# Attention core with a PSUM bank shared by one head's scores and the transposed row maxima: the tensor engine's waits on the maxima copies, at start-up and in the final pass

A Trainium2 kernel in raw Bass, reviewed for correctness before it was run.

## The reference

~~~python
import numpy as np
import jax
import jax.numpy as jnp
def _softmax(x, axis=-1):
    return jax.nn.softmax(x, axis=axis)
def _gelu(x):
    return jax.nn.gelu(x, approximate=True)
def _silu(x):
    return jax.nn.silu(x)
def _sigmoid(x):
    return jax.nn.sigmoid(x)
def _layernorm(x, axis=-1, eps=1e-05):
    m = jnp.mean(x, axis=axis, keepdims=True)
    v = jnp.var(x, axis=axis, keepdims=True)
    return (x - m) / jnp.sqrt(v + eps)
def _scatter_add(tgt, idx, src, axis=0):
    return tgt.at[idx].add(src)
def _segment_sum(src, seg, n):
    return jax.ops.segment_sum(src, seg, n)
kernel_name = 'mk_seq_postln_d1_jaxref_r8_77414c'
def setup_inputs(seed: int=0):
    np.random.seed(seed)
    _w = jnp.asarray
    def _L0_attn_setup():
        import math
        import jax, jax.numpy as jnp
        import numpy as np
        EMBED_DIM = 128
        NUM_HEADS = 16
        HEAD_DIM = EMBED_DIM // NUM_HEADS
        def _xavier(key, fan_in, fan_out):
            lim = math.sqrt(6.0 / (fan_in + fan_out))
            return jax.random.uniform(key, (fan_out, fan_in), jnp.float32, -lim, lim)
        key = jax.random.key(seed)
        kx, kq, kk, kv, ko = jax.random.split(key, 5)
        B, L = (4, 256)
        x = jax.random.normal(kx, (B, L, EMBED_DIM), jnp.float32)
        return {'x': x, 'wq': _xavier(kq, EMBED_DIM, EMBED_DIM), 'bq': jnp.zeros((EMBED_DIM,), jnp.float32), 'wk': _xavier(kk, EMBED_DIM, EMBED_DIM), 'bk': jnp.zeros((EMBED_DIM,), jnp.float32), 'wv': _xavier(kv, EMBED_DIM, EMBED_DIM), 'bv': jnp.zeros((EMBED_DIM,), jnp.float32), 'wo': _xavier(ko, EMBED_DIM, EMBED_DIM), 'bo': jnp.zeros((EMBED_DIM,), jnp.float32)}
    _L0_attn_in = _L0_attn_setup()
    def _L0_ffn_setup():
        import jax, jax.numpy as jnp
        import numpy as np
        D_IN, D_HID = (128, 512)
        def _ternary(key, shape):
            return jax.random.randint(key, shape, -1, 2).astype(jnp.float32)
        def _tlin(x, w, s):
            return jnp.einsum('bsi,oi->bso', x, w) * s
        key = jax.random.key(seed)
        ks = jax.random.split(key, 12)
        inv = lambda fan: 1.0 / np.sqrt(fan).astype(np.float32)
        return {'x': jax.random.normal(ks[0], (4, 256, D_IN), dtype=jnp.float32), 'w1_w': _ternary(ks[1], (D_HID, D_IN)), 'w1_s': jax.random.uniform(ks[2], (D_HID,), dtype=jnp.float32) * inv(D_IN), 'w2_w': _ternary(ks[3], (D_HID, D_IN)), 'w2_s': jax.random.uniform(ks[4], (D_HID,), dtype=jnp.float32) * inv(D_IN), 'h1_w': _ternary(ks[5], (D_HID, D_HID)), 'h1_s': jax.random.uniform(ks[6], (D_HID,), dtype=jnp.float32) * inv(D_HID), 'h2_w': _ternary(ks[7], (D_HID, D_HID)), 'h2_s': jax.random.uniform(ks[8], (D_HID,), dtype=jnp.float32) * inv(D_HID), 'w3_w': _ternary(ks[9], (D_IN, D_HID)), 'w3_s': jax.random.uniform(ks[10], (D_IN,), dtype=jnp.float32) * inv(D_HID)}
    _L0_ffn_in = _L0_ffn_setup()
    _d = {'L0_attn_x': _L0_attn_in['x'], 'L0_attn_wq': _L0_attn_in['wq'], 'L0_attn_bq': _L0_attn_in['bq'], 'L0_attn_wk': _L0_attn_in['wk'], 'L0_attn_bk': _L0_attn_in['bk'], 'L0_attn_wv': _L0_attn_in['wv'], 'L0_attn_bv': _L0_attn_in['bv'], 'L0_attn_wo': _L0_attn_in['wo'], 'L0_attn_bo': _L0_attn_in['bo'], 'L0_ffn_w1_w': _L0_ffn_in['w1_w'], 'L0_ffn_w1_s': _L0_ffn_in['w1_s'], 'L0_ffn_w2_w': _L0_ffn_in['w2_w'], 'L0_ffn_w2_s': _L0_ffn_in['w2_s'], 'L0_ffn_h1_w': _L0_ffn_in['h1_w'], 'L0_ffn_h1_s': _L0_ffn_in['h1_s'], 'L0_ffn_h2_w': _L0_ffn_in['h2_w'], 'L0_ffn_h2_s': _L0_ffn_in['h2_s'], 'L0_ffn_w3_w': _L0_ffn_in['w3_w'], 'L0_ffn_w3_s': _L0_ffn_in['w3_s']}
    _x0 = _d['L0_attn_x']
    _d['L0_attn_x'] = jax.random.normal(jax.random.fold_in(jax.random.key(seed), 1), (2, 1024, 128), dtype=_x0.dtype)
    del _x0
    return _d
def reference(L0_attn_x, L0_attn_wq, L0_attn_bq, L0_attn_wk, L0_attn_bk, L0_attn_wv, L0_attn_bv, L0_attn_wo, L0_attn_bo, L0_ffn_w1_w, L0_ffn_w1_s, L0_ffn_w2_w, L0_ffn_w2_s, L0_ffn_h1_w, L0_ffn_h1_s, L0_ffn_h2_w, L0_ffn_h2_s, L0_ffn_w3_w, L0_ffn_w3_s):
    def _L0_attn_ref(x, wq, bq, wk, bk, wv, bv, wo, bo):
        import math
        import jax, jax.numpy as jnp
        import numpy as np
        EMBED_DIM = 128
        NUM_HEADS = 16
        HEAD_DIM = EMBED_DIM // NUM_HEADS
        def _xavier(key, fan_in, fan_out):
            lim = math.sqrt(6.0 / (fan_in + fan_out))
            return jax.random.uniform(key, (fan_out, fan_in), jnp.float32, -lim, lim)
        B, L, D = x.shape
        H, Dh = (NUM_HEADS, HEAD_DIM)
        def proj(w, b):
            return (jnp.einsum('bld,ed->ble', x, w) + b).reshape(B, L, H, Dh).transpose(0, 2, 1, 3)
        q, k, v = (proj(wq, bq), proj(wk, bk), proj(wv, bv))
        scale = 1.0 / math.sqrt(H)
        scores = jnp.einsum('bhqd,bhkd->bhqk', q, k) * scale
        attn = jax.nn.softmax(scores, axis=-1)
        out = jnp.einsum('bhqk,bhkd->bhqd', attn, v)
        out = out.transpose(0, 2, 1, 3).reshape(B, L, D)
        return jnp.einsum('bld,ed->ble', out, wo) + bo
    def _L0_ffn_ref(x, w1_w, w1_s, w2_w, w2_s, h1_w, h1_s, h2_w, h2_s, w3_w, w3_s):
        import jax, jax.numpy as jnp
        import numpy as np
        D_IN, D_HID = (128, 512)
        def _ternary(key, shape):
            return jax.random.randint(key, shape, -1, 2).astype(jnp.float32)
        def _tlin(x, w, s):
            return jnp.einsum('bsi,oi->bso', x, w) * s
        h = jax.nn.silu(_tlin(x, w1_w, w1_s)) * _tlin(x, w2_w, w2_s)
        h = jax.nn.gelu(_tlin(h, h1_w, h1_s), approximate=False)
        h = jax.nn.gelu(_tlin(h, h2_w, h2_s), approximate=False)
        return _tlin(h, w3_w, w3_s)
    x = L0_attn_x
    x = _layernorm(x + _L0_attn_ref(x, L0_attn_wq, L0_attn_bq, L0_attn_wk, L0_attn_bk, L0_attn_wv, L0_attn_bv, L0_attn_wo, L0_attn_bo), axis=-1)
    x = _layernorm(x + _L0_ffn_ref(x, L0_ffn_w1_w, L0_ffn_w1_s, L0_ffn_w2_w, L0_ffn_w2_s, L0_ffn_h1_w, L0_ffn_h1_s, L0_ffn_h2_w, L0_ffn_h2_s, L0_ffn_w3_w, L0_ffn_w3_s), axis=-1)
    return x
_drawn_inputs = setup_inputs
def setup_inputs(seed=0):
    import zlib
    import numpy as np
    out = dict(_drawn_inputs(seed))
    spreads = {'L0_attn_bq': (0.0, 0.8),
     'L0_attn_bk': (0.0, 0.8),
     'L0_attn_bv': (0.0, 0.1),
     'L0_attn_bo': (0.0, 0.1)}
    factors = {'L0_ffn_w1_w': 8.0,
     'L0_ffn_w1_s': 8.0,
     'L0_ffn_w2_w': 8.0,
     'L0_ffn_w2_s': 8.0,
     'L0_ffn_h1_w': 8.0,
     'L0_ffn_h1_s': 8.0,
     'L0_ffn_h2_w': 8.0,
     'L0_ffn_h2_s': 8.0,
     'L0_ffn_w3_w': 8.0,
     'L0_ffn_w3_s': 8.0}
    for name, (base, spread) in spreads.items():
        noise = np.random.default_rng([zlib.crc32(name.encode()), seed]).standard_normal(out[name].shape)
        drawn = base * np.exp(spread * noise) if base else spread * noise
        out[name] = jnp.asarray(drawn.astype(out[name].dtype))
    for name, factor in factors.items():
        out[name] = (out[name] * factor).astype(out[name].dtype)
    return out
~~~

## The kernel before

This version deadlocked:

~~~text
DeadlockException: Deadlock detected!
simulate(): machine quiescent with 56 timeline(s) still parked — deadlock:
  core 0 I-1179: parked on SemWait { wait: SyncWait { sync_type: semaphore, id: 138, ant_name: Some("scores"), wait_mode: sem_ge_imm, wait_value: Some(511), wait_reg: None }, receive_overhead_ns: 8 }
  core 0 I-1181: parked on DeviceAcquire { device: Engine { engine: Activation, component: WAIT_STAGE }, role: OTHER, parts: DeviceParts { mask: 65535, mode: 0 } }
  core 0 I-1183: parked on DeviceAcquire { device: Engine { engine: Activation, component: WAIT_STAGE }, role: OTHER, parts: DeviceParts { mask: 65535, mode: 0 } }
  core 0 I-1185: parked on DeviceAcquire { device: Engine { engine: Activation, component: WAIT_STAGE }, role: OTHER, parts: DeviceParts { mask: 65535, mode: 0 } }
  core 0 I-1534: parked on SemWait { wait: SyncWait { sync_type: semaphore, id: 160, ant_name: Some("var_ready"), wait_mode: sem_ge_imm, wait_value: Some(1), wait_reg: None }, receive_overhead_ns: 35 }
  core 0 I-1536: parked on DeviceAcquire { device: Engine { engine: Pool, component: WAIT_STAGE }, role: OTHER, parts: DeviceParts { mask: 65535, mode: 0 } }
  core 0 I-1538: parked on DeviceAcquire { device: Engine { engine: Pool, component: WAIT_STAGE }, role: OTHER, parts: DeviceParts { mask: 65535, mode: 0 } }
  core 0 I-1540: parked on DeviceAcquire { device: Engine { engine: Pool, component: WAIT_STAGE }, role: OTHER, parts: DeviceParts { mask: 65535, mode: 0 } }
[cut]
~~~

~~~python
from contextlib import ExitStack
import concourse.bass as bass
from concourse import mybir
ALU = mybir.AluOpType
ACT = mybir.ActivationFunctionType
AX = mybir.AxisListType
F32 = mybir.dt.float32
BF16 = mybir.dt.bfloat16
P = 128
B, L, D = 2, 1024, 128
H, DH = 16, 8
HID = 512
TOK = B * L
SCALE = 1.0 / H ** 0.5
EPS = 1e-5
C = 512
NC_ = TOK // C
HG = 4
NG = H // HG
G_ALL = B * NG
QC = L // C
U_ALL = G_ALL * QC
KT = L // P
PARTS = 3
ROWS = DH * PARTS * PARTS
MROWS = ROWS + PARTS
QT = C // P
TURNS = HG * QT
LEAD = 7
TSTEP = 5
PER = 4
STEPS = PER * KT
ITERS = U_ALL // PER
LOAD_INC = [16 * 2 * PARTS, 16 * PARTS]
STORE_INC = 16 * PARTS
MROW_INC = 16
MT = HID // P
TILES = C // P
ST_BANK = [0, 1, 7, 1]
MAX_BANK, PV_BANK, T_BANK = 2, 6, 7
JOB_BANKS = [0, 1, 6, 7]
GATE_BANK, WO_BANK, X1T_BANK, GELU_BANK, W3_BANK = 0, 4, 6, 4, 0
PIECES = [(0, 0, 4), (1, 0, 4), (2, 0, 4), (3, 0, 3), (3, 3, 4)]
JOBS = [("k", 0), ("k", 1), ("q", 0), ("q", 1), ("k", 2), ("k", 3), ("q", 2), ("q", 3)]
def build(nc, xT, x, wqT, wkT, wvT, woT, bq, bk, bv, bo, w1T, w2T, h1T, h2T, w3T,
          w1s, w2s, h1s, h2s, w3s, k_dram, q_dram, den_dram, out):
    with ExitStack() as ctx:
        def sb(name, shape, dt=F32):
            return ctx.enter_context(nc.sbuf_tensor(name, shape, dt))
        def sem(name):
            return ctx.enter_context(nc.semaphore(name))
        xT_sb = sb("xT_sb", [P, TOK])
        xres = sb("xres", [P, TOK // P, D])
        wq_sb, wk_sb, wv_sb = (sb(f"w{n}_sb", [P, D]) for n in "qkv")
        wo_sb = sb("wo_sb", [P, NG, D])
        w1_sb, w2_sb = sb("w1_sb", [P, HID]), sb("w2_sb", [P, HID])
        h1_sb, h2_sb = sb("h1_sb", [P, MT, HID]), sb("h2_sb", [P, MT, HID])
        w3_sb = sb("w3_sb", [P, MT, D])
        bq_sb, bk_sb = sb("bq_sb", [P, 1]), sb("bk_sb", [P, 1])
        bv_bc, bo_bc, s3_bc = (sb(n, [P, D]) for n in ("bv_bc", "bo_bc", "s3_bc"))
        s_sb = {n: sb(f"{n}_sb", [P, MT]) for n in ("w1s", "w2s", "h1s", "h2s")}
        ident, ident_bf = sb("ident", [P, P]), sb("ident_bf", [P, P], BF16)
        qk = sb("qk", [P, 4 * HG * L], BF16)
        qx = qk[:, 0:2 * HG * L].rearrange("p (s c h t) -> p s c h t", s=2, c=QC, h=HG)
        kx = qk[:, 2 * HG * L:4 * HG * L].rearrange("p (s h t) -> p s h t", s=2, h=HG)
        attn = sb("attn", [P, U_ALL, C])
        hid = [qk[:, :].bitcast(F32).rearrange("p (m t) -> p m t", m=MT),
               attn[:, :, :].rearrange("p u c -> p (u c)").rearrange("p (m t) -> p m t", m=MT)]
        proj = sb("proj", [P, len(JOBS), C])
        prt = sb("prt", [P, 2 * PARTS * TOK], BF16)
        part = {n: prt[:, a * PARTS * TOK:(a + 1) * PARTS * TOK].rearrange("p (i t) -> p i t", i=PARTS)
                for a, n in enumerate("qk")}
        later = prt[:, :].bitcast(F32)
        den = [proj[:, :, :], later[:, 0:8 * C].rearrange("p (u c) -> p u c", c=C)]
        x1T = later[:, 8 * C:12 * C]
        den_c = [sb(f"den_c{n}", [P, 16 * k]) for n, k in enumerate((8, 6, 1, 1))]
        v_sb = sb("v_sb", [P, G_ALL, KT, HG * DH])
        v_pad = sb("v_pad", [P, 2, KT, HG, 32])
        probs = sb("probs", [P, 2, HG, C])
        negmax = sb("negmax", [P, 2, TURNS])
        zeros = sb("zeros", [P, TURNS])
        mrest = sb("mrest", [P, TURNS])
        mpart = sb("mpart", [P, 2, P // TURNS, TURNS], BF16)
        mT = sb("mT", [P, 2, P], BF16)
        x1 = sb("x1", [P, TOK // P, D])
        gate = sb("gate", [P, 2, C])
        z = sb("z", [P, 2, TILES, D])
        stats, mv = sb("stats", [P, TILES, 6]), sb("mv", [P, 2, TILES, 2])
        veps, rstd, power = sb("veps", [P, TILES]), sb("rstd", [P, 2, TILES]), sb("power", [P, TILES])
        ps = ctx.enter_context(nc.psum_tensor("ps", [P, 8, C], F32))
        ps_t = ps[:, T_BANK, :].bitcast(BF16)[:, 0:P]
        in_x = [sem(f"in_x{c}") for c in range(NC_)]
        in_k, in_q, in_v, in_b = sem("in_k"), sem("in_q"), sem("in_v"), sem("in_b")
        in_mid = sem("in_mid")
        in_ffn = sem("in_ffn")
        ones_set = sem("ones_set")
        ident_ready = sem("ident_ready")
        job_done = sem("job_done")
        v_proj = sem("v_proj")
        proj_ready = sem("proj_ready")
        split_act = sem("split_act")
        split_dve = sem("split_dve")
        split_pool = sem("split_pool")
        v_ready = sem("v_ready")
        k_out = [sem(f"k_out{b}") for b in range(B)]
        q_out = [sem(f"q_out{c}") for c in range(NC_)]
        rows_in = [[sem(f"rows_in{s}{c}") for c in range(QC)] for s in range(2)]
        v_staged = sem("v_staged")
        max_scores = sem("max_scores")
        max_taken = sem("max_taken")
        msplit_step = sem("msplit_step")
        max_split = sem("max_split")
        max_turned = sem("max_turned")
        max_copied = sem("max_copied")
        mrow_in = [sem(f"mrow_in{s}") for s in range(2)]
        scores = sem("scores")
        exp_done = sem("exp_done")
        pv_done = sem("pv_done")
        unit_out = sem("unit_out")
        den_set = [sem(f"den_set{b}") for b in range(B)]
        DEN = [(0, 0, 8), (1, 0, 6), (1, 6, 7), (1, 7, 8)]
        den_in = [sem(f"den_in{n}") for n in range(len(DEN))]
        den_ready = sem("den_ready")
        den_out = sem("den_out")
        den_back = [sem(f"den_back{n}") for n in range(len(DEN))]
        xres_ready = sem("xres_ready")
        w3_ready = sem("w3_ready")
        chunk_normed = sem("chunk_normed")
        wo_done = sem("wo_done")
        z_ready = sem("z_ready")
        stats_ready = sem("stats_ready")
        var_ready = sem("var_ready")
        pow_step = sem("pow_step")
        rstd_ready = sem("rstd_ready")
        x1_ready = sem("x1_ready")
        x1_turned = sem("x1_turned")
        x1T_ready = sem("x1T_ready")
        gate_mm = sem("gate_mm")
        act_tile = sem("act_tile")
        h0_ready = sem("h0_ready")
        gelu_mm = sem("gelu_mm")
        w3_done = sem("w3_done")
        out_ready = sem("out_ready")
        out_in = sem("out_in")
        block = ctx.enter_context(nc.Block())
        @block.sync
        def _(sp):
            xT_c = xT.rearrange("p (c t) -> c p t", c=NC_)
            sp.dma_start(xT_sb[:, 0:C], xT_c[0]).then_inc(in_x[0], 16)
            sp.dma_start(xT_sb[:, C:2 * C], xT_c[1]).then_inc(in_x[1], 16)
            sp.dma_start(bk_sb[:], bk).then_inc(in_b, 16)
            sp.dma_start(bq_sb[:], bq).then_inc(in_b, 16)
            sp.dma_start(wv_sb[:], wvT).then_inc(in_v, 16)
            for c in range(2, NC_):
                sp.dma_start(xT_sb[:, c * C:(c + 1) * C], xT_c[c]).then_inc(in_x[c], 16)
            sp.dma_start(bv_bc[:], bv.partition_broadcast(P)).then_inc(in_v, 16)
            def store_k(b):
                for i in range(PARTS):
                    sp.dma_start(k_dram[i, :, b * NG:(b + 1) * NG].rearrange("d g h t -> (g h) d t"),
                                 part["k"][:, i, b * L:(b + 1) * L]).then_inc(k_out[b], 16)
            def store_q(c):
                b, qc = c // QC, c % QC
                for i in range(PARTS):
                    sp.dma_start(q_dram[i, :, qc, b * NG:(b + 1) * NG].rearrange("d g h t -> (g h) d t"),
                                 part["q"][:, i, c * C:(c + 1) * C]).then_inc(q_out[c], 16)
            def load_k(g, slot):
                for j in range(PARTS):
                    r = slice(DH * PARTS * j, DH * PARTS * (j + 1))
                    src = k_dram[j, :, bass.ds(g, 1)].rearrange("d o h t -> o d (h t)")
                    sp.dma_start(kx[r, slot].rearrange("r h t -> r (h t)"),
                                 src.broadcast_to([PARTS, DH, HG * L])).then_inc(rows_in[slot][0], 16)
            def load_q(g, slot, qc):
                for j in range(PARTS):
                    r = slice(DH * PARTS * j, DH * PARTS * (j + 1))
                    sp.dma_start(qx[r, slot, qc].rearrange("r h t -> r (h t)"),
                                 q_dram[:, :, qc, bass.ds(g, 1)].rearrange("i d o h t -> (i d) (o h t)"))\
                      .then_inc(rows_in[slot][qc], 16)
            def load_rows(g, slot):
                load_k(g, slot)
                load_q(g, slot, 0)
                load_q(g, slot, 1)
            def load_max(i, w):
                slot, qc = w // QC % 2, w % QC
                sp.wait_ge(max_copied, i * PER + w + 1)
                sp.dma_start(qx[ROWS:MROWS, slot, qc, :, :].rearrange("i h t -> i (h t)"),
                             mT[0:PARTS * TURNS, w % 2, :]).then_inc(mrow_in[w % 2], 16)
            sp.wait_ge(ones_set, 1)
            sp.wait_ge(split_dve, 2 * 3)
            store_k(0)
            sp.wait_ge(split_dve, 3 * 3)
            store_q(0)
            sp.wait_ge(k_out[0], STORE_INC)
            load_k(0, 0)
            sp.wait_ge(split_dve, 4 * 3)
            sp.wait_ge(q_out[0], STORE_INC)
            load_q(0, 0, 0)
            store_q(1)
            sp.wait_ge(q_out[1], STORE_INC)
            load_q(0, 0, 1)
            load_rows(1, 1)
            load_max(0, 0)
            sp.wait_ge(split_pool, 2 * 3)
            store_k(1)
            for c in range(QC):
                sp.wait_ge(split_pool, (3 + c) * 3)
                store_q(QC + c)
            sp.wait_ge(k_out[1], STORE_INC)
            for c in (2, 3):
                sp.wait_ge(q_out[c], STORE_INC)
            def units(i, last):
                load_max(i, 1)
                load_max(i, 2)
                if not last:
                    sp.wait_ge(scores, i * (STEPS * HG) + STEPS * HG // 2)
                    load_rows(i * 2 + 2, 0)
                load_max(i, 3)
                if not last:
                    load_max(i, 4)
                    sp.wait_ge(scores, i * (STEPS * HG) + STEPS * HG)
                    load_rows(i * 2 + 3, 1)
            with sp.Fori(0, ITERS - 1) as i:
                units(i, False)
            sp.dma_start(xres[:], x.rearrange("(t p) d -> p t d", p=P)).then_inc(in_mid, 16)
            sp.dma_start(bo_bc[:], bo.partition_broadcast(P)).then_inc(in_mid, 16)
            sp.wait_ge(ones_set, 2)
            for j in range(HG):
                sp.dma_start(wo_sb[32 * j:32 * j + DH, :, :],
                             woT.rearrange("(g j d) e -> j d g e", g=NG, j=HG)[j]).then_inc(in_mid, 16)
            for n, dst, src in ((in_ffn, w1_sb[:], w1T), (in_ffn, w2_sb[:], w2T),
                                (in_ffn, h1_sb[:], h1T.rearrange("(k p) o -> p k o", p=P)),
                                (in_ffn, h2_sb[:], h2T.rearrange("(k p) o -> p k o", p=P)),
                                (in_ffn, w3_sb[:], w3T.rearrange("(k p) o -> p k o", p=P)),
                                (in_ffn, s3_bc[:], w3s.partition_broadcast(P)),
                                (in_ffn, s_sb["w1s"][:], w1s), (in_ffn, s_sb["w2s"][:], w2s),
                                (in_ffn, s_sb["h1s"][:], h1s), (in_ffn, s_sb["h2s"][:], h2s)):
                sp.dma_start(dst, src).then_inc(n, 16)
            units(ITERS - 1, True)
            def gather(n):
                b, u0, u1 = DEN[n]
                sp.wait_ge(unit_out, b * 8 + u1)
                for j in range(HG):
                    row = attn[32 * j + DH:32 * j + DH + 1, b * 8 + u0:b * 8 + u1, :]
                    sp.dma_start(den_c[n][32 * j:32 * j + 32, :],
                                 row.rearrange("o u c -> o (u c)").rearrange("o (x y) -> o x y", x=32))\
                      .then_inc(den_in[n], 16)
            def spread(n):
                b, u0, u1 = DEN[n]
                sp.wait_ge(den_ready, n + 1)
                dram = den_dram[:, (b * 8 + u0) * C:(b * 8 + u1) * C]
                sp.dma_start(dram.rearrange("j (x y) -> j x y", x=32), den_c[n][:, :]).then_inc(den_out, 16)
                sp.wait_ge(den_out, 16 * n + 16)
                sp.wait_ge(den_set[b], 1)
                for j in range(HG):
                    sp.dma_start(den[b][32 * j:32 * j + DH, u0:u1, :].rearrange("p u c -> p (u c)"),
                                 dram[j].partition_broadcast(DH)).then_inc(den_back[n], 16)
            gather(0)
            spread(0)
            gather(1)
            spread(1)
            gather(2)
            gather(3)
            spread(2)
            spread(3)
            out_t = out.rearrange("(t p) d -> p t d", p=P)
            for n, (c, t0, t1) in enumerate(PIECES):
                sp.wait_ge(out_ready, n + 1)
                at = slice(c * TILES + t0, c * TILES + t1)
                sp.dma_start(out_t[:, at, :], xres[:, at, :]).then_inc(out_in, 16)
            sp.wait_ge(out_in, 16 * len(PIECES))
        @block.scalar
        def _(act):
            act.dma_start(wk_sb[:], wkT).then_inc(in_k, 16)
            act.dma_start(wq_sb[:], wqT).then_inc(in_q, 16)
            act.wait_ge(in_b, 32)
            for n, (name, c) in enumerate(JOBS):
                act.wait_ge(job_done, n + 1)
                nc.scalar.activation(proj[:, n, :], ps[:, JOB_BANKS[n % 4], :], ACT.Identity,
                                     bias=(bq_sb if name == "q" else bk_sb)[:, 0:1]).then_inc(proj_ready, 1)
                act.wait_ge(proj_ready, n + 1)
                nc.scalar.activation(part[name][:, 0, c * C:(c + 1) * C], proj[:, n, :],
                                     ACT.Copy).then_inc(split_act, 1)
            def exps(i, k, heads=range(HG)):
                for h in heads:
                    act.wait_ge(scores, i * (STEPS * HG) + k * HG + h + 1)
                    nc.scalar.activation(probs[:, k % 2, h, :], ps[:, ST_BANK[h], :], ACT.Exp,
                                         scale=SCALE).then_inc(exp_done, 1)
            attn_flat = attn[:, :, :].rearrange("p u c -> p (u c)")
            def copy_max(i, w):
                act.wait_ge(max_turned, i * PER + w + 1)
                nc.scalar.activation(mT[:, w % 2, :], ps_t, ACT.Copy).then_inc(max_copied, 1)
            def units(i, last):
                for k in range(STEPS):
                    if not (last and k == STEPS - 1):
                        exps(i, k + 1, (0, 1))
                    if k % KT == KT - 1:
                        act.wait_ge(pv_done, i * STEPS + k + 1)
                        nc.scalar.activation(attn_flat[:, bass.ds(i * (PER * C) + k // KT * C, C)],
                                             ps[:, PV_BANK, :], ACT.Copy).then_inc(unit_out, 1)
                    if not (last and k == STEPS - 1):
                        exps(i, k + 1, (2, 3))
                    if k % KT == TSTEP and not (last and k // KT == PER - 1):
                        copy_max(i, k // KT + 1)
            copy_max(0, 0)
            exps(0, 0)
            with act.Fori(0, ITERS - 1) as i:
                units(i, False)
            units(ITERS - 1, True)
            act.wait_ge(in_ffn, 160)
            def copy_x1(c):
                act.wait_ge(x1_turned, c + 1)
                nc.scalar.activation(x1T[:, c * C:(c + 1) * C], ps[:, X1T_BANK + c % 2, :], ACT.Copy)\
                  .then_inc(x1T_ready, 1)
            copy_x1(0)
            for n in range(NC_ * MT):
                c, m = n // MT, n % MT
                act.wait_ge(gate_mm, n + 1)
                if n >= 2:
                    act.wait_ge(h0_ready, n - 1)
                nc.scalar.activation(gate[:, n % 2, :], ps[:, GATE_BANK + 2 * (n % 2), :], ACT.Silu,
                                     scale=s_sb["w1s"][:, m:m + 1]).then_inc(act_tile, 1)
                if m == 1 and c + 1 < NC_:
                    copy_x1(c + 1)
            for layer, scale in enumerate(("h1s", "h2s")):
                dst = hid[1 - layer]
                def chunk(c):
                    for m in range(MT):
                        act.wait_ge(gelu_mm, c * MT + layer * (NC_ * MT) + m + 1)
                        nc.scalar.activation(dst[:, m, bass.ds(c * C, C)], ps[:, GELU_BANK + m, :], ACT.Gelu,
                                             scale=s_sb[scale][:, m:m + 1]).then_inc(act_tile, 1)
                with act.Fori(0, NC_) as c:
                    chunk(c)
        @block.gpsimd
        def _(pool):
            nc.gpsimd.memset(kx[64:MROWS, :, :, :], 1.0).then_inc(ones_set, 1)
            pool.wait_ge(ones_set, 1)
            nc.gpsimd.memset(wo_sb[:], 0.0).then_inc(ones_set, 1)
            nc.gpsimd.memset(ident[:], 1.0).then_inc(ident_ready, 1)
            pool.wait_ge(ident_ready, 1)
            nc.gpsimd.affine_select(out=ident[:], in_=ident[:], compare_op=ALU.is_equal, fill=0.0, base=0,
                                    pattern=[[-1, P]], channel_multiplier=1).then_inc(ident_ready, 1)
            pool.wait_ge(ident_ready, 2)
            nc.gpsimd.tensor_copy(ident_bf[:], ident[:]).then_inc(ident_ready, 1)
            nc.gpsimd.memset(power[:], -0.5).then_inc(ones_set, 1)
            nc.gpsimd.memset(v_pad[:], 1.0).then_inc(ones_set, 1)
            nc.gpsimd.memset(mpart[:], 0.0).then_inc(ones_set, 1)
            nc.gpsimd.memset(zeros[:], 0.0).then_inc(ones_set, 1)
            pool.wait_ge(ones_set, 6)
            def stage_v(g, slot):
                nc.gpsimd.tensor_copy(
                    v_pad[:, slot, :, :, 0:DH],
                    v_sb[:, :, :, :].rearrange("p g k (h d) -> p (g k) h d", h=HG)[:, bass.ds(g * KT, KT), :, :]
                ).then_inc(v_staged, 1)
            def split(n):
                name, c = JOBS[n]
                at = slice(c * C, (c + 1) * C)
                done = 3 * (n - 4)
                pool.wait_ge(split_act, n + 1)
                nc.gpsimd.tensor_tensor(proj[:, n, :], proj[:, n, :], part[name][:, 0, at],
                                        ALU.subtract).then_inc(split_pool, 1)
                pool.wait_ge(split_pool, done + 1)
                nc.gpsimd.tensor_copy(part[name][:, 1, at], proj[:, n, :]).then_inc(split_pool, 1)
                pool.wait_ge(split_pool, done + 2)
                nc.gpsimd.tensor_tensor(part[name][:, 2, at], proj[:, n, :], part[name][:, 1, at],
                                        ALU.subtract).then_inc(split_pool, 1)
            def split_max(i, w):
                m, parts = negmax[:, w % 2, :], mpart[:, w % 2, :, :]
                done = i * (3 * PER) + 3 * w
                pool.wait_ge(max_taken, i * (PER * TURNS) + w * TURNS + TURNS)
                nc.gpsimd.tensor_tensor(parts[:, 0, :], m, zeros[:], ALU.add).then_inc(msplit_step, 1)
                pool.wait_ge(msplit_step, done + 1)
                nc.gpsimd.tensor_tensor(mrest[:], m, parts[:, 0, :], ALU.subtract).then_inc(msplit_step, 1)
                pool.wait_ge(msplit_step, done + 2)
                nc.gpsimd.tensor_tensor(parts[:, 1, :], mrest[:], zeros[:], ALU.add)\
                  .then_inc(msplit_step, 1)
                pool.wait_ge(msplit_step, done + 3)
                nc.gpsimd.tensor_tensor(parts[:, 2, :], mrest[:], parts[:, 1, :], ALU.subtract)\
                  .then_inc(max_split, 1)
            split(4)
            split(5)
            pool.wait_ge(v_ready, 2)
            stage_v(0, 0)
            stage_v(1, 1)
            split_max(0, 0)
            split(6)
            split(7)
            pool.wait_ge(v_ready, NC_)
            def units(i, last):
                split_max(i, 1)
                split_max(i, 2)
                if not last:
                    pool.wait_ge(pv_done, i * STEPS + STEPS // 2)
                    stage_v(i * 2 + 2, 0)
                split_max(i, 3)
                if not last:
                    split_max(i, 4)
                    pool.wait_ge(pv_done, i * STEPS + STEPS)
                    stage_v(i * 2 + 3, 1)
            with pool.Fori(0, ITERS - 1) as i:
                units(i, False)
            pool.wait_ge(split_dve, 4 * 3)
            pool.wait_ge(split_pool, 3 * 4)
            for stored in (*k_out, *q_out):
                pool.wait_ge(stored, STORE_INC)
            for b in range(B):
                nc.gpsimd.memset(den[b], 1.0).then_inc(den_set[b], 1)
            pool.wait_ge(in_mid, 96)
            nc.gpsimd.tensor_tensor(xres[:], xres[:], bo_bc[:, :].unsqueeze(1).broadcast_to([P, TOK // P, D]),
                                    ALU.add).then_inc(xres_ready, 1)
            pool.wait_ge(in_ffn, 160)
            nc.gpsimd.tensor_tensor(w3_sb[:], w3_sb[:], s3_bc[:, :].unsqueeze(1).broadcast_to([P, MT, D]),
                                    ALU.mult).then_inc(w3_ready, 1)
            units(ITERS - 1, True)
            for n in range(NC_ + len(PIECES)):
                pool.wait_ge(var_ready, n + 1)
                k = TILES if n < NC_ else PIECES[n - NC_][2] - PIECES[n - NC_][1]
                nc.gpsimd.tensor_scalar(veps[:, 0:k], mv[:, n % 2, 0:k, 1], EPS, None, ALU.add)\
                  .then_inc(pow_step, 1)
                pool.wait_ge(pow_step, n + 1)
                nc.gpsimd.tensor_tensor(rstd[:, n % 2, 0:k], veps[:, 0:k], power[:, 0:k], ALU.pow)\
                  .then_inc(rstd_ready, 1)
        @block.vector
        def _(dve):
            def split(n):
                name, c = JOBS[n]
                at = slice(c * C, (c + 1) * C)
                done = 3 * n
                dve.wait_ge(split_act, n + 1)
                nc.vector.tensor_tensor(proj[:, n, :], proj[:, n, :], part[name][:, 0, at],
                                        ALU.subtract).then_inc(split_dve, 1)
                dve.wait_ge(split_dve, done + 1)
                nc.vector.tensor_copy(part[name][:, 1, at], proj[:, n, :]).then_inc(split_dve, 1)
                dve.wait_ge(split_dve, done + 2)
                nc.vector.tensor_tensor(part[name][:, 2, at], proj[:, n, :], part[name][:, 1, at],
                                        ALU.subtract).then_inc(split_dve, 1)
            for n in range(4):
                split(n)
            dve.wait_ge(in_v, 32)
            for c in range(NC_):
                dve.wait_ge(v_proj, c + 1)
                b, k0 = c // (NC_ // B), (c % (NC_ // B)) * TILES
                nc.vector.tensor_tensor(
                    v_sb[:, b * NG:(b + 1) * NG, k0:k0 + TILES, :],
                    ps[:, MAX_BANK + c, :].rearrange("p (t g e) -> p g t e", t=TILES, g=NG),
                    bv_bc[:, :].rearrange("p (g e) -> p g e", g=NG).unsqueeze(2)
                    .broadcast_to([P, NG, TILES, HG * DH]),
                    ALU.add).then_inc(v_ready, 1)
            def turn(i, t):
                dve.wait_ge(max_scores, i * (PER * TURNS) + t + 1)
                if t % TURNS == 0 and t >= 2 * TURNS:
                    dve.wait_ge(max_split, i * PER + t // TURNS - 1)
                bank = MAX_BANK + 2 * (t % 2)
                nc.vector.tensor_reduce(negmax[:, t // TURNS % 2, t % TURNS:t % TURNS + 1],
                                        ps[:, bank:bank + 2, :], AX.XY, ALU.max, negate=True)\
                  .then_inc(max_taken, 1)
            for t in range(TURNS + LEAD):
                turn(0, t)
            def units(i, last):
                for k in range(STEPS):
                    for t in (TURNS + LEAD + 2 * k, TURNS + LEAD + 2 * k + 1):
                        if not (last and t >= PER * TURNS):
                            turn(i, t)
            with dve.Fori(0, ITERS - 1) as i:
                units(i, False)
            units(ITERS - 1, True)
            def invert(n):
                dve.wait_ge(den_in[n], 64)
                nc.vector.reciprocal(den_c[n][:], den_c[n][:]).then_inc(den_ready, 1)
            def norm(c):
                b, qc = c // QC, c % QC
                if c == 0:
                    dve.wait_ge(den_back[0], 64)
                if c == QC:
                    dve.wait_ge(den_back[1], 64)
                for g in range(NG):
                    u = g * QC + qc
                    if b == B - 1 and g == NG - 1:
                        dve.wait_ge(den_back[2 + qc], 64)
                    ins = nc.vector.tensor_tensor(attn[:, b * 8 + u, :], attn[:, b * 8 + u, :],
                                                  den[b][:, u, :], ALU.mult)
                ins.then_inc(chunk_normed, 1)
            def layernorm(n, psum, add, dst):
                tiles = dst.shape[1]
                zc, m = z[:, n % 2, 0:tiles], mv[:, n % 2]
                nc.vector.tensor_tensor(zc, psum.rearrange("p (t d) -> p t d", t=tiles), add, ALU.add)\
                  .then_inc(z_ready, 1)
                dve.wait_ge(z_ready, n + 1)
                for t in range(tiles):
                    ins = nc.vector.bn_stats(stats[:, t, :], zc[:, t, :])
                ins.then_inc(stats_ready, 1)
                dve.wait_ge(stats_ready, n + 1)
                for t in range(tiles):
                    ins = nc.vector.bn_aggr(m[:, t, :], stats[:, t, :])
                ins.then_inc(var_ready, 1)
                dve.wait_ge(rstd_ready, n + 1)
                for t in range(tiles):
                    ins = nc.vector.tensor_scalar(dst[:, t, :], zc[:, t, :], m[:, t, 0:1],
                                                  rstd[:, n % 2, t:t + 1], ALU.subtract, ALU.mult)
                return ins
            def gated(c):
                for m in range(MT):
                    n = c * MT + m
                    dve.wait_ge(act_tile, n + 1)
                    nc.vector.scalar_tensor_tensor(out=hid[0][:, m, c * C:(c + 1) * C],
                                                   in0=ps[:, GATE_BANK + 2 * (n % 2) + 1, :], scalar=s_sb["w2s"][:, m:m + 1],
                                                   in1=gate[:, n % 2, :], op0=ALU.mult, op1=ALU.mult)\
                      .then_inc(h0_ready, 1)
            def first(c):
                dve.wait_ge(wo_done, c + 1)
                if c == 0:
                    dve.wait_ge(xres_ready, 1)
                at = slice(c * TILES, (c + 1) * TILES)
                layernorm(c, ps[:, WO_BANK + c % 2, :], xres[:, at, :], x1[:, at, :]).then_inc(x1_ready, 1)
            invert(0)
            norm(0)
            norm(1)
            invert(1)
            invert(2)
            invert(3)
            first(0)
            dve.wait_ge(in_ffn, 160)
            for c in range(1, NC_):
                if c + 1 < NC_:
                    norm(c + 1)
                first(c)
                gated(c - 1)
            gated(NC_ - 1)
            for n, (c, t0, t1) in enumerate(PIECES):
                dve.wait_ge(w3_done, n + 1)
                at = slice(c * TILES + t0, c * TILES + t1)
                layernorm(NC_ + n, ps[:, W3_BANK + n % 4, 0:(t1 - t0) * P], x1[:, at, :], xres[:, at, :])\
                  .then_inc(out_ready, 1)
        @block.tensor
        def _(pe):
            for n, (name, c) in enumerate(JOBS):
                pe.wait_ge(in_x[c], 16)
                if n == 0:
                    pe.wait_ge(in_k, 16)
                if n == 2:
                    pe.wait_ge(in_q, 16)
                if n >= 4:
                    pe.wait_ge(proj_ready, n - 3)
                nc.tensor.matmul(ps[:, JOB_BANKS[n % 4], :], (wq_sb if name == "q" else wk_sb)[:],
                                 xT_sb[:, c * C:(c + 1) * C], start=True, stop=True).then_inc(job_done, 1)
                if n == 3:
                    pe.wait_ge(in_v, 32)
                    for c in range(NC_):
                        pe.wait_ge(in_x[c], 16)
                        for t in range(TILES):
                            ins = nc.tensor.matmul(ps[:, MAX_BANK + c, t * P:(t + 1) * P],
                                                   xT_sb[:, c * C + t * P:c * C + (t + 1) * P], wv_sb[:],
                                                   start=True, stop=True)
                        ins.then_inc(v_proj, 1)
            def turn(i, t, half):
                slot, qc, h, q = t // (QC * TURNS) % 2, t // TURNS % QC, t % TURNS // QT, t % QT
                if half == 0:
                    if t >= 2:
                        pe.wait_ge(max_taken, i * (PER * TURNS) + t - 1)
                    if t % TURNS == 0:
                        inc = LOAD_INC[qc]
                        pe.wait_ge(rows_in[slot][qc], i * inc + (t // (PER * TURNS) + 1) * inc)
                ins = nc.tensor.matmul(ps[:, MAX_BANK + 2 * (t % 2) + half, :],
                                       qx[0:ROWS, slot, qc, h, q * P:(q + 1) * P],
                                       kx[0:ROWS, slot, h, half * C:(half + 1) * C], start=True, stop=True)
                if half == 1:
                    ins.then_inc(max_scores, 1)
            def turn_max(i, w):
                pe.wait_ge(max_split, i * PER + w + 1)
                if w > 0:
                    pe.wait_ge(exp_done, i * (STEPS * HG) + ((w - 1) * KT + TSTEP + 1) * HG + 3)
                nc.tensor.transpose(ps_t, mpart[:, w % 2, :, :].rearrange("p i t -> p (i t)"), ident_bf[:])\
                  .then_inc(max_turned, 1)
            def score(i, k, h):
                w, kt = k // KT, k % KT
                slot, qc = w // QC % 2, w % QC
                if k > 0 or h == 3:
                    pe.wait_ge(exp_done, i * (STEPS * HG) + k * HG + (1 - HG, 0, 3 - HG, 2)[h])
                if h == 2 and (kt == TSTEP + 2 - KT or (kt == TSTEP + 2 and k > 0)):
                    pe.wait_ge(max_copied, i * PER + (k - TSTEP - 2) // KT + 2)
                if kt == 0 and h == 0:
                    pe.wait_ge(mrow_in[w % 2], i * (PER // 2 * MROW_INC) + (w // 2 + 1) * MROW_INC)
                nc.tensor.matmul(ps[:, ST_BANK[h], :], kx[0:MROWS, slot, h, kt * P:(kt + 1) * P],
                                 qx[0:MROWS, slot, qc, h, :], start=True, stop=True)\
                  .then_inc(scores, 1)
            def product(i, k):
                w, kt = k // KT, k % KT
                if kt == 0 and w % QC == 0:
                    pe.wait_ge(v_staged, i * (PER // QC) + w // QC + 1)
                pe.wait_ge(exp_done, i * (STEPS * HG) + k * HG + HG)
                for h in range(HG):
                    ins = nc.tensor.matmul(ps[32 * h:32 * h + 32, PV_BANK, :], v_pad[:, w // QC, kt, h, :],
                                           probs[:, k % 2, h, :], start=(kt == 0), stop=(kt == KT - 1),
                                           tile_position=(0, 32 * h))
                ins.then_inc(pv_done, 1)
            pe.wait_ge(v_ready, NC_)
            for t in range(TURNS + LEAD):
                turn(0, t, 0)
                turn(0, t, 1)
            pe.wait_ge(proj_ready, len(JOBS))
            pe.wait_ge(ident_ready, 3)
            turn_max(0, 0)
            for h in range(HG):
                score(0, 0, h)
            def units(i, last):
                for k in range(STEPS):
                    more = not (last and k == STEPS - 1)
                    t = TURNS + LEAD + 2 * k
                    end = PER * TURNS if last else 2 * PER * TURNS
                    for h in (0, 1, 2):
                        if more:
                            score(i, k + 1, h)
                    product(i, k)
                    if t < end:
                        turn(i, t, 0)
                    if more:
                        score(i, k + 1, 3)
                    if t < end:
                        turn(i, t, 1)
                    if t + 1 < end:
                        turn(i, t + 1, 0)
                        turn(i, t + 1, 1)
                    if k % KT == TSTEP and not (last and k // KT == PER - 1):
                        turn_max(i, k // KT + 1)
            with pe.Fori(0, ITERS - 1) as i:
                units(i, False)
            units(ITERS - 1, True)
            def out_proj(c):
                b, qc = c // QC, c % QC
                pe.wait_ge(chunk_normed, c + 1)
                if c == 0:
                    pe.wait_ge(in_mid, 96)
                    pe.wait_ge(unit_out, U_ALL)
                if c >= 2:
                    pe.wait_ge(z_ready, c - 1)
                for t in range(TILES):
                    for g in range(NG):
                        ins = nc.tensor.matmul(ps[:, WO_BANK + c % 2, t * P:(t + 1) * P],
                                               attn[:, b * 8 + g * QC + qc, t * P:(t + 1) * P], wo_sb[:, g, :],
                                               start=(g == 0), stop=(g == NG - 1))
                ins.then_inc(wo_done, 1)
            def turn_x1(c):
                pe.wait_ge(x1_ready, c + 1)
                if c >= 2:
                    pe.wait_ge(x1T_ready, c - 1)
                for t in range(TILES):
                    ins = nc.tensor.transpose(ps[:, X1T_BANK + c % 2, t * P:(t + 1) * P],
                                              x1[:, c * TILES + t, :], ident[:])
                ins.then_inc(x1_turned, 1)
            def gate_products(c, ms):
                pe.wait_ge(x1T_ready, c + 1)
                for m in ms:
                    n = c * MT + m
                    if n >= 2:
                        pe.wait_ge(h0_ready, n - 1)
                    for a, w in enumerate((w1_sb, w2_sb)):
                        ins = nc.tensor.matmul(ps[:, GATE_BANK + 2 * (n % 2) + a, :], w[:, m * P:(m + 1) * P],
                                               x1T[:, c * C:(c + 1) * C], start=True, stop=True)
                    ins.then_inc(gate_mm, 1)
            out_proj(0)
            out_proj(1)
            turn_x1(0)
            pe.wait_ge(in_ffn, 160)
            for c in range(NC_):
                if c + 2 < NC_:
                    out_proj(c + 2)
                gate_products(c, (0, 1))
                if c + 1 < NC_:
                    turn_x1(c + 1)
                gate_products(c, (2, 3))
            for layer, w in enumerate((h1_sb, h2_sb)):
                src = hid[layer]
                with pe.Fori(0, NC_) as c:
                    if layer == 0:
                        pe.wait_ge(h0_ready, c * MT + MT)
                    for m in range(MT):
                        pe.wait_ge(act_tile, c * MT + (layer + 1) * (NC_ * MT) + m - MT + 1)
                        for k in range(MT):
                            ins = nc.tensor.matmul(ps[:, GELU_BANK + m, :], w[:, k, m * P:(m + 1) * P],
                                                   src[:, k, bass.ds(c * C, C)],
                                                   start=(k == 0), stop=(k == MT - 1))
                        ins.then_inc(gelu_mm, 1)
            pe.wait_ge(w3_ready, 1)
            for n, (c, t0, t1) in enumerate(PIECES):
                pe.wait_ge(act_tile, (2 * NC_ + c + 1) * MT)
                if n >= 4:
                    pe.wait_ge(z_ready, NC_ + n - 3)
                for t in range(t0, t1):
                    for k in range(MT):
                        ins = nc.tensor.matmul(ps[:, W3_BANK + n % 4, (t - t0) * P:(t - t0 + 1) * P],
                                               hid[0][:, k, c * C + t * P:c * C + (t + 1) * P], w3_sb[:, k, :],
                                               start=(k == 0), stop=(k == MT - 1))
                ins.then_inc(w3_done, 1)
def kernel(L0_attn_x, L0_attn_wq, L0_attn_bq, L0_attn_wk, L0_attn_bk, L0_attn_wv, L0_attn_bv,
           L0_attn_wo, L0_attn_bo, L0_ffn_w1_w, L0_ffn_w1_s, L0_ffn_w2_w, L0_ffn_w2_s,
           L0_ffn_h1_w, L0_ffn_h1_s, L0_ffn_h2_w, L0_ffn_h2_s, L0_ffn_w3_w, L0_ffn_w3_s):
    import numpy as np
    import concourse.bacc as bacc
    from concourse.bass_utils import run_bass_kernel_spmd
    def columns(v, n):
        return np.ascontiguousarray(np.asarray(v).reshape(n, -1).T)
    def turned(w):
        return np.ascontiguousarray(np.asarray(w).T)
    x = np.ascontiguousarray(np.asarray(L0_attn_x).reshape(TOK, D))
    arrays = {
        "xT": turned(x), "x": x,
        "wqT": turned(L0_attn_wq), "wkT": turned(L0_attn_wk), "wvT": turned(L0_attn_wv),
        "woT": turned(L0_attn_wo),
        "bq": columns(L0_attn_bq, 1), "bk": columns(L0_attn_bk, 1),
        "bv": np.ascontiguousarray(L0_attn_bv), "bo": np.ascontiguousarray(L0_attn_bo),
        "w1T": turned(L0_ffn_w1_w), "w2T": turned(L0_ffn_w2_w),
        "h1T": turned(L0_ffn_h1_w), "h2T": turned(L0_ffn_h2_w), "w3T": turned(L0_ffn_w3_w),
        "w1s": columns(L0_ffn_w1_s, MT), "w2s": columns(L0_ffn_w2_s, MT),
        "h1s": columns(L0_ffn_h1_s, MT), "h2s": columns(L0_ffn_h2_s, MT),
        "w3s": np.ascontiguousarray(L0_ffn_w3_s),
    }
    nc = bacc.Bacc("TRN2", target_bir_lowering=False, num_devices=1)
    args = {n: nc.dram_tensor(f"in_{n}", a.shape, F32, kind="ExternalInput").ap() for n, a in arrays.items()}
    k_dram = nc.dram_tensor("parts_k", (PARTS, DH, G_ALL, HG, L), BF16, kind="Internal").ap()
    q_dram = nc.dram_tensor("parts_q", (PARTS, DH, QC, G_ALL, HG, C), BF16, kind="Internal").ap()
    den_dram = nc.dram_tensor("den", (HG, U_ALL * C), F32, kind="Internal").ap()
    out = nc.dram_tensor("out", (TOK, D), F32, kind="ExternalOutput").ap()
    build(nc, k_dram=k_dram, q_dram=q_dram, den_dram=den_dram, out=out, **args)
    r = run_bass_kernel_spmd(nc, [{f"in_{n}": a for n, a in arrays.items()}], core_ids=[0])
    return r.results[0]["out"].reshape(B, L, D)
~~~

## The change

Bank 7 serves two purposes: head 2's score tile and the transposed row maxima that ScalarE copies into `mT`. The score matmul that next writes the bank waits until the pending copy has been taken. The change writes that wait in terms of the unit index `w`. It tells `score` when it runs in the peeled last pass, in whose last unit no further maxima are turned, and puts the wait for the very first copy explicitly before the first head-2 score.

~~~diff
--- before.py
+++ after.py
@@ -568,15 +568,15 @@
                 if w > 0:
                     pe.wait_ge(exp_done, i * (STEPS * HG) + ((w - 1) * KT + TSTEP + 1) * HG + 3)
                 nc.tensor.transpose(ps_t, mpart[:, w % 2, :, :].rearrange("p i t -> p (i t)"), ident_bf[:])\
                   .then_inc(max_turned, 1)
-            def score(i, k, h):
+            def score(i, k, h, last=False):
                 w, kt = k // KT, k % KT
                 slot, qc = w // QC % 2, w % QC
                 if k > 0 or h == 3:
                     pe.wait_ge(exp_done, i * (STEPS * HG) + k * HG + (1 - HG, 0, 3 - HG, 2)[h])
-                if h == 2 and (kt == TSTEP + 2 - KT or (kt == TSTEP + 2 and k > 0)):
-                    pe.wait_ge(max_copied, i * PER + (k - TSTEP - 2) // KT + 2)
+                if h == 2 and kt == TSTEP + 2 and not (last and w == PER - 1):
+                    pe.wait_ge(max_copied, i * PER + w + 2)
                 if kt == 0 and h == 0:
                     pe.wait_ge(mrow_in[w % 2], i * (PER // 2 * MROW_INC) + (w // 2 + 1) * MROW_INC)
                 nc.tensor.matmul(ps[:, ST_BANK[h], :], kx[0:MROWS, slot, h, kt * P:(kt + 1) * P],
                                  qx[0:MROWS, slot, qc, h, :], start=True, stop=True)\
@@ -598,17 +598,19 @@
             pe.wait_ge(proj_ready, len(JOBS))
             pe.wait_ge(ident_ready, 3)
             turn_max(0, 0)
             for h in range(HG):
+                if h == 2:
+                    pe.wait_ge(max_copied, 1)
                 score(0, 0, h)
             def units(i, last):
                 for k in range(STEPS):
                     more = not (last and k == STEPS - 1)
                     t = TURNS + LEAD + 2 * k
                     end = PER * TURNS if last else 2 * PER * TURNS
                     for h in (0, 1, 2):
                         if more:
-                            score(i, k + 1, h)
+                            score(i, k + 1, h, last)
                     product(i, k)
                     if t < end:
                         turn(i, t, 0)
                     if more:
~~~

## The check

The check is the build for the chip, then a run in the instruction-level simulator with its race detector on. The run must end, and the outputs must be finite and agree with the reference within bounds. The ways it can end:

A. it passes
B. a data race: two accesses to the same memory (SBUF, PSUM or DRAM) that nothing orders, a PSUM bank conflict among them
C. a semaphore race: a wait that different increments can meet, or an increment or clear that is not ordered with a wait and can change what the wait sees
D. deadlock or hang: instructions wait on each other for ever, whether the build finds the cycle, the simulator stops, or the run times out
E. NaN or inf turns up in an output or on the way
F. wrong values: finite, but they differ from the reference by more than the check allows
G. a read of memory that was never written or still holds another tile's data, or an access out of bounds
H. the build refuses the kernel: no space, an operand or instruction that the hardware rules do not allow, or a check of the builder such as low-precision accumulation
I. the chip stops the program with an error

## The review, before the run

**Least trusted place: bank 7 and `max_copied`.**

The old wait fired at k=31 of the peeled pass and asked for 3·4+5 = 17. `copy_max` runs 1 + 3·4 + 3 = 16 times. That matches the parked `scores >= 511`, which is score (3,31,2).

The new test is `kt == TSTEP + 2 and not (last and w == PER - 1)`, waiting for `i * PER + w + 2`.
- Looped passes: k = 7, 15, 23, 31 ask for 4i+2 to 4i+5. ScalarE supplies these at steps 5, 13, 21, 29.
- Last pass: k = 7, 15, 23 ask for 14, 15, 16, and all three exist. k=31 asks for nothing, and no transpose precedes it because `turn_max` is skipped for `k // KT == PER - 1`.
- The dropped `TSTEP + 2 - KT` arm equals −1, so it never matched.

Ordering on bank 7:
- `turn_max(i,1)` waits for `exp_done` 128i+27, the Exp that read score (i,6,2).
- Score (i,7,2), one PE step later, waits for the copy.
- ScalarE reaches `copy_max` after exps of k=6. PE issued all four of those scores before the transpose, so there is no cycle.
- At start-up, `max_copied >= 1` is already implied, because score (0,0,0) waits on `mrow_in[0]` and that DMA follows the copy. The added wait cannot block.

**Other score banks.** Heads 1 and 3 share bank 1. The offsets `(1 - HG, 0, 3 - HG, 2)` make head 1 wait for the previous head 3, and head 3 wait for the current head 1. Head 0 owns bank 0.

**PV bank 6.** The unit copy sits between exps (0,1) and (2,3). The next `start` product waits for the fourth exp, which is later in ScalarE order.

**Totals at loop end.** Scores and exps are 4+384+124 = 512. `pv_done` is 128, `unit_out` 16, `max_split` 1+12+3 = 16. `mrow_in` thresholds 32i+16(w//2+1) match the loads. No other wait in the last pass exceeds its supply.

**Buffer reuse in attention.**
- `probs[k%2]` is rewritten only after score k, which follows product k−2.
- `load_rows` waits for 64 or 128 scores per pass, after the slot's last turns.
- `stage_v` waits on `pv_done`.
- `mpart`, `mT` and `negmax` each have a two-unit margin.

**Tail, which the deadlocked run had not reached in full.**
- `gather(3)` waits for 16 units. The SP order of gather 2, gather 3, spread 2, spread 3 agrees with DVE's inverts.
- `norm(2)` and `norm(3)` wait for `den_back[2]` and `den_back[3]` exactly at u=6 and u=7.
- Projection banks 4 and 5 are reused under `z_ready >= c-1`. Banks 6 and 7 follow `unit_out` 16, then `x1T_ready`.
- Gate banks 0–3 are guarded by `h0_ready >= n-1`. That DVE step follows the Silu through `act_tile`.
- Gelu banks 4–7: the wait is 16(layer+1)+4c+m−3, exactly the previous reader of bank 4+m. Layer 1 begins at 29, so its chunk is already written.
- W3 reuses bank 0 only at n=4, after `z_ready >= 5`.
- `hid[0]` over `qk`, `hid[1]` over `attn`, and `x1T` and `den[1]` over `prt` are overwritten after their last readers. Pool waits for every store before its memset, and `x1T` is disjoint from `den[1]`.
- PE, ScalarE and DVE interleave over c = 0..3 without a cycle: `turn_x1(c+1)` needs `first(c+1)`, which precedes `gated(c)` on DVE.
- The layernorm handshake with Pool is nine rounds on both sides, with piece widths 4, 4, 4, 3, 1.

**Initialisation and numerics.** Unused `den` and `v_pad` entries are 1.0 and unused `wo_sb` rows are 0. `hid` is fully written before it is read. The nine bf16 products keep roughly fp32 scores, the subtracted maximum comes from the same parts, and the denominator is at least about 1. Scales, biases and variance follow the reference.

**Build.** The change only adds a Python argument and ordinary waits.

The residue is a race or numeric miss in the tail, or one that the stopped run had hidden.

A 0.87, B 0.04, C 0.01, D 0.03, E 0.01, F 0.02, G 0.01, H 0.005, I 0.005

Forecast: A.

## The result

The version passed the check.

## Why

**What the earlier run decides.** The version before parked an ScalarE instruction on `scores` with `wait_value: Some(511)`. In `exps` the value is `i * (STEPS * HG) + k * HG + h + 1`, and 3·128 + 31·4 + 2 + 1 = 511. The missing matmul is therefore score (3,31,2), in the peeled pass.

In code order, PE reaches that score at step k=30, through `score(i, k + 1, h)`. The old condition put a wait for 3·4 + (31−7)//8 + 2 = 17 in front of it.

`max_copied` is raised only by `copy_max`: once at start-up, four times in each of three looped passes, and three times in the last pass. That makes 16. ScalarE's last copy stands at step k=21, ahead of its parked Exp at step k=30, and no later one exists. PE waited for a copy that nobody makes, and ScalarE waited for PE. PE's own parked line lies in the cut part of the message, so that half is counted from the code.

**What the change does.** `not (last and w == PER - 1)` removes exactly that wait. It is safe to remove, because `turn_max` is skipped for the same unit by `not (last and k // KT == PER - 1)`. No transpose is left in bank 7 to protect. Everywhere else `i * PER + w + 2` equals the old number at k = 7, 15, 23, 31, and the removed arm compared `kt` with −1.

**What still orders bank 7.**
- Transpose after Exp: `((w - 1) * KT + TSTEP + 1) * HG + 3` gives 27 for w=1, the Exp of (6,2), the last head-2 score that PE issues before the transpose.
- Score after copy: (i,7,2) comes one PE step later and waits for 4i+2.
- Copy after transpose: ScalarE waits `max_turned` and reaches `copy_max` after the Exps of k=6, whose scores PE has already issued.

Slips nearby, all not run:
- Exempting the whole last pass would leave (3,7,2) unordered with the copy, since the `exp_done` waits in front of it reach no further than the Exp of (6,3), which ScalarE runs before the copy.
- `w + 1` would ask for a copy already made.
- `TSTEP + 1` would place the wait in PE order before the transpose that feeds it, a deadlock.

**The transpose's own supply.** `turn_max(i,1)` needs turn t=31, issued at PE step k=4 (23 + 2·4 = 31), one step earlier. With `TSTEP` at 3 the transpose would stand before its own input. Not run.

**Start-up.** The new wait for 1 before head 2 is already implied. Score (0,0,0) waits for `mrow_in[0]`, and `load_max` issues that DMA only after `max_copied` reaches 1. Placed before `turn_max(0, 0)`, the same wait would hang. Not run.

**The tail.** `out_proj(0)` waits for `unit_out` 16, and ScalarE makes that last copy after all its Exps. Banks 6 and 7 are then free for `turn_x1`. The Gelu wait 16(layer+1) + 4c + m − 3 counts up to the last reader of bank 4+m, except in chunk 0 of the first layer: there the banks were last read by the first layernorm and by `copy_x1`, which `x1_ready` and ScalarE's order before the awaited Silu cover.

**Not settled.** The pass covers the two edits together, so it does not show whether the start-up wait matters. It gives no numeric margin and does not say which tail waits are necessary.

## On a chip

The Trainium skill's page "ScalarE: Activation LUTs" gives Exp a budget of 400 ULP. The check counts a PSUM bank conflict among the data races, and the version passed; such a collision on bank 7 is a fault which the skill's page "PSUM — Partial Sum Buffer" says raises an error and can corrupt data on hardware; the waits counted above are what keep PE and ScalarE apart there. No run on a chip is shown.

## The review in hindsight

The forecast was right. The deciding step was to count both sides of one semaphore: 17 asked for at k=31 of the peeled pass against 1 + 3·4 + 3 = 16 copies made, then to tie that to the parked `scores >= 511` by naming score (3,31,2). It then checked that the exemption in `score` matches the one around `turn_max`, so that the removed wait protected nothing, and that the waits kept in the last pass (14, 15, 16) all have a copy.

It also saw that the start-up wait is redundant through `mrow_in[0]`, and that the dropped arm could never match.

One real weakness: "`mpart`, `mT` and `negmax` each have a two-unit margin" quotes no line. For `mT` there is no direct wait before the overwrite. The order runs through PE, whose score at `kt == 0` waits for the `mrow_in` of the earlier unit before the later transpose is issued. The conclusion holds, but the reader has to find that chain. The phrase "exactly the previous reader of bank 4+m" also does not hold for chunk 0 of the first Gelu layer, where the wait counts a Silu that reads another bank; other waits order that chunk.

## What to carry to other kernels

When a software pipeline has a peeled last pass, count every increment of a semaphore over prologue, loop and last pass, and compare the total with the largest value any wait asks for. If the last pass skips a producer, check that the matching wait is skipped under the same condition: a wider one can leave an access unordered, and a narrower one can hang. When a wait is removed, name the access it protected and show that this access no longer happens or is ordered by something else. In a deadlock report, turn the parked wait value back into loop indices first, because, where one engine raises the semaphore in order, it points to an increment that never came; that instruction may itself be held by another wait, which has to be found next.
